# A change to a kernel

A Trainium2 kernel in raw Bass for eight cores. Each change is traced through the code before it is run; then its result is given, and at the end why.

## The inputs

From the reference program:

~~~python
kernel_name = 'mk_seq_postln_d1_jaxref_r4_085bc8'
~~~

The reference program's inputs, by name, type and shape, before any split over the cores:

~~~text
L0_attn_x: float32 [8, 1024, 256]
L0_attn_ln_gamma: float32 [256]
L0_attn_ln_beta: float32 [256]
L0_attn_Wq: float32 [256, 256]
L0_attn_bq: float32 [256]
L0_attn_Wk: float32 [256, 256]
L0_attn_bk: float32 [256]
L0_attn_Wv: float32 [256, 256]
L0_attn_bv: float32 [256]
L0_attn_Wo: float32 [256, 256]
L0_attn_bo: float32 [256]
L0_ffn_W_r: float32 [256, 256]
L0_ffn_W_k: float32 [256, 256]
L0_ffn_W_v: float32 [256, 256]
L0_ffn_mu_r: float32 [256]
L0_ffn_mu_k: float32 [256]
~~~

## The kernel

This version passes the check below. Parts that the changes do not touch are left out, as marked.

~~~python
from contextlib import ExitStack
import concourse.bass as bass
from concourse import mybir
F32 = mybir.dt.float32
F16 = mybir.dt.float16
I32 = mybir.dt.int32
ALU = mybir.AluOpType
ACT = mybir.ActivationFunctionType
AX = mybir.AxisListType
NCORES = 8
P = 128
L, D = 1024, 256
H, DH = 16, 16
HG = 4
NG = H // HG
NT = L // P
CH = 512
CT = CH // P
HALVES = L // CH
KC = D // P
PAIR = DH // 2
ROWS = PAIR * H
FEED = ((0, 2), (2, 4), (4, 6), (6, 7), (7, 8))
FEED_PLACE = ((0, 0), (1, 0), (0, 0), (1, 0), (1, 1))
BEFORE = {2: 0, 3: 1, 4: 1}
NE = len(FEED)
ET = max(t1 - t0 for t0, t1 in FEED)
ST = ET * P
# ... lines 29 to 31 left out
SLOTS = len(QPART)
STACK = SLOTS * DH
SHIFT = 2
HALF = P // 2
PAIRS = H // 2
GP = HG // 2
MROWS = SHIFT * HG
MSCALE = 2.0 ** -14
MASKED, SELECT = -65504.0, 32768.0
TINY = 1e-30
EXPONENT_MASK = 0x7F800000
VW = 32
RING = 4
VECTORS = ("gamma", "beta", "bq", "bk", "bv", "mu_r", "mu_k")
# ... lines 46 to 51 stand in the diff
WARM, WARM_LOADED, WARM_TURNED, WARM_STACKS = 20, 28, 7, 5
EARLY_BANKS = (S1_BANKS[2], ACC, DENSE, S2_BANKS[2], ACC, DENSE, S2_BANKS[2], DENSE)
START = 28.0
EARLY = 3
HUNGRY, STARVED, PATIENCE = 1.1, 0.27, 4.3
FIRST, LAST = ("split", "klow", "qlow", "mload"), ("x2",)
ORDER = {"S": ("12!", "T", "22!", "1!", "2!", "11!", "D!", "P", "12", "D"),
         "P": ("T", "12!", "11!", "P", "22!", "D!", "1!", "12", "D", "2!"),
         "D": ("22!", "D!", "T", "12!", "11!", "1!", "2!", "P", "D", "12")}
def packed(w):
    return [(0, 2), (1, 3)] if w <= CH // 2 else [(0,), (1,), (2,), (3,)]
def first_pass_items(t0, t1):
    out = []
# ... lines 65 to 69 left out
def second_pass_units(t0, t1):
    before, diagonal = list(range(t0)), list(range(t0, t1))
    order = before[:1]
    for j in range(max(t0, t1 - t0)):
        order += diagonal[j:j + 1] + before[1 + j:2 + j]
    return [(j, max(0, j - t0) * P, j >= t0) for j in order]
ITEMS = [first_pass_items(t0, t1) for t0, t1, g in STAGES]
UNITS = [(n, *u) for n, (t0, t1, g) in enumerate(STAGES) for u in second_pass_units(t0, t1)]
WIDTH = [(STAGES[n][1] - STAGES[n][0]) * P - o for n, j, o, _ in UNITS]
FIRST_UNIT = [min(U for U, u in enumerate(UNITS) if u[0] == n) for n in range(NS)]
LAST_UNIT = [max(U for U, u in enumerate(UNITS) if u[0] == n) for n in range(NS)]
DIAGONAL = [U for U, u in enumerate(UNITS) if u[3]]
ENTRIES = [(U, heads) for U in range(len(UNITS)) for heads in packed(WIDTH[U])]
# ... lines 83 to 110 stand in the diff
            (("xk", e), "DVE", 0.38 * tiles), (("kproj", e), "PE", us["PE"]), (("xr", e), "DVE", 0.38 * tiles),
            (("relu", e), "ACT", us["ACT"] + 0.1), (("square", e), "ACT", us["ACT"] + 0.1), (("rproj", e), "PE", us["PE"]),
            (("gate", e), "ACT", us["ACT"] + 0.1), (("kv", e), "PE", us["PE"]), (("ff", e), "DVE", us["DVE"] + 0.1),
            (("z", e), *(("POOL", us["POOL"]) if early else ("DVE", us["DVE"] + 0.1))),
            (("moments2", e), "DVE", 0.5 * tiles), (("rdev2", e), "POOL", 1.4),
            (("ln2", e), *(("ACT", 0.6 * tiles) if early else ("DVE", 0.4 * tiles))), (("out", e), "SP", 0.5)]
    def stage_maximum(n):
        return [(("highest", n), "DVE", 0.2)] * (STAGES[n][0] >= CT) + [
            (("split", n), "POOL", 0.9), (("mturn", n), "PE", 0.1), (("mrow", n), "ACT", 0.1 + 0.12 * (STAGES[n][1] - STAGES[n][0])),
            (("mload", n), "SP", 0.9)]
    landing = {"mload": 2.4, "write": 2.2, "stack": 2.8}
    chains = [[START + 30 + 8 * e, [(("x2", e), "POOL", 1.0 * (FEED[e][1] - FEED[e][0]))]] for e in range(NE)]
    chains += [[START + 4.0, [(("klow", 0), "POOL", 1.3), (("klow", 1), "POOL", 1.3), (("write", "k", 1, 1), "SP", 1.0)]],
# ... lines 124 to 130 left out
        kind = step[0]
# ... lines 132 to 148 left out
    mturn_use, dense_use = {}, {}
    now = START
    for _ in range(200000):
        if not (item < len(items) or piece < len(PIECES) or chains or feed < NE):
            break
        while True:
            able = [c for c in chains if c[1] and c[1][0][1] != "PE" and c[0] <= now and in_turn(c[1][0][0])
                    and (c[1][0][1] != "POOL" or free["POOL"] <= now + 0.1)]
            if not able:
                break
            chain = min(able, key=lambda c: (c[1][0][0][0] in LAST, c[1][0][0][0] not in FIRST, c[0]))
            step, engine, us = chain[1].pop(0)
            ahead.discard(step)
            start = max(free[engine], chain[0])
            free[engine] = start + us
            chain[0] = start + us + (landing.get(step[0], 2.2) if engine == "SP" else 0.15)
            steps.append(step)
            done(step, start, chain[0], chain)
# ... lines 167 to 182 stand in the diff
        first = (item < len(items) and s1_open
                 and all(stacks[u][STAGES[n][2]] <= now for u in range((STAGES[n][1] - 1) // CT + 1)))
        sums = (piece < len(PIECES) and cut.get(PIECES[piece][0], 1e9) <= now
                and (PIECES[piece] != (FIRST_UNIT[UNITS[PIECES[piece][0]][0]], 0) or acc_free <= now))
        U = ENTRIES[entries[entry]][0] if entry < len(ENTRIES) else 0
        second = (entry < len(ENTRIES) and s2_open and shifted[UNITS[U][0]] <= now
                  and (U < RING or LAST_PIECE[U - RING] < piece))
        backlog1, backlog2 = free["DVE"] - now, free["ACT"] - now
        whole1, whole2 = item % 2 == 0, entry % 2 == 0
        both1, both2 = first and whole1 and s1_two, second and whole2 and s2_two
        mixed = first and second
        if mixed and items[item][1] % 2 == entries[entry] % 2:
# ... lines 195 to 212 left out
        if kind_mode != mode:
            at = max(at, max(array) + 0.105)
        mode = kind_mode
        def stream(row, us):
            nonlocal at
            begin = max([at] + (array if row is None else [array[row]]))
            for r in (0, 1) if row is None else (row,):
                array[r] = begin + us
            at = begin + 0.004
            return begin + us
        if pick == "T":
            step = turns[0][1].pop(0)[0]
# ... lines 225 to 232 stand in the diff
                    _, i = items[item]
                    t, half, heads, w, diagonal = ITEMS[n][i]
# ... lines 235 to 241 stand in the diff
                else:
                    U, heads = ENTRIES[entries[entry]]
                    steps.append(("weights", entries[entry]))
                    end = stream(entries[entry] % 2, len(heads) * WIDTH[U] / 2400 + 0.022)
                    free["ACT"] = max(free["ACT"], end + 0.2) + len(heads) * WIDTH[U] / 1200 + 0.05
                    s2_read.append(free["ACT"] + 0.17)
                    entry += 1
                    if entry == len(entries) or ENTRIES[entries[entry]][0] != U:
                        cut[U] = 1e9 if U in DIAGONAL else free["ACT"] + 0.2
                        if U in DIAGONAL:
                            chains.append([free["ACT"] + 0.13, [(("cut", U), "POOL", 0.6)]])
            if len(pick) == 2:
                partner[steps[-2]] = steps[-1]
        elif pick == "P":
            U, k = PIECES[piece]
            steps.append(("pv", U, k))
            end = stream(None, WIDTH[U] / (2 if WIDTH[U] > CH // 2 else 1) * 4 / 2400 + 0.052) + 0.2
            piece += 1
            probs_read.append(end)
            if U == LAST_UNIT[UNITS[U][0]] and piece == LAST_PIECE[U] + 1:
                m = UNITS[U][0]
                chains.append([end, [(("osum", m), "ACT", 0.4), (("oturn", m), "PE", 0.11 * (STAGES[m][1] - STAGES[m][0])),
                                     (("onorm", m), "DVE", 0.5)]])
                acc_free = 1e9
        else:
            chain = fills[0]
            step, _, us = chain[1].pop(0)
# ... lines 269 to 276 stand in the diff
STEPS, PARTNER = attention_order()
# ... lines 278 to 284 stand in the diff
def banks_read(which):
    return {slot: 1 + max(use for s, use in which if s == slot) for slot, _ in which}.items()
def stage_read(n):
    return banks_read([S1_SLOT["max", n, i] for i in range(len(ITEMS[n]))])
def weights_made(U):
    return banks_read([S2_SLOT["weights", i] for i, (V, _) in enumerate(ENTRIES) if V == U])
SECOND_PASS = min(i for i, s in enumerate(STEPS) if s[0] in ("weights", "pv", *READ_BY))
def program(nc, x, vectors, wq, wk, wv, bo, wo, wr, wkk, wvv, cos, sin, out):
    ctx = ExitStack()
    with ctx:
        scope = [ctx]
        def sb(name, shape, dt=F32):
            return scope[-1].enter_context(nc.sbuf_tensor(name, shape, dt))
        def dram(name, shape, dt):
            return nc.dram_tensor(name, shape, dt, kind="Internal").ap()
        def sem(name):
            return ctx.enter_context(nc.semaphore(name))
        banks = [ctx.enter_context(nc.psum_tensor(f"bank{i}", [P, CH], F32)) for i in range(8)]
        q_dram = dram("q_parts", [HALVES, SLOTS, 2, ROWS, CH], F16)
        k_dram = dram("k_parts", [HALVES, SLOTS, 2, ROWS, CH], F16)
        ident = sb("ident", [P, P])
# ... lines 306 to 309 left out
        w_sb = {n: sb(f"w_{n}", [P, KC, D]) for n in weight}
# ... lines 311 to 315 left out
        x_sb = sb("x_sb", [P, NT, D])
# ... lines 317 to 333 left out
        mturn = sb("mturn", [MROWS, 2, CH], F16)
        osum = sb("osum", [P, 2, CH])
        orec = sb("orec", [P, NS, CT * HG])
        y1T = sb("y1T", [P, KC, L + 1])
        NORM0, NORM1, NORM2 = 0, HALVES, HALVES + NE
        stats = sb("stats", [P, HALVES + 2 * NE, CT, 6])
# ... lines 340 to 346 left out
        oattn = sb("oattn", [P, NT, D])
# ... lines 348 to 361 left out
        atT = sb("atT", [P, 2, KC, ST])
        y = sb("y", [P, 2, ET, D])
        y1 = sb("y1", [P, 2, ET, D])
# ... lines 365 to 371 left out
        s_x = [sem(f"x_loaded{i}") for i in range(HALVES + 1)]
        s_vectors, s_bo, s_ones = sem("vectors_loaded"), sem("bo_loaded"), sem("ones_rows_loaded")
        s_w = {n: sem(f"w_{n}_loaded") for n in weight}
        s_table = [sem(f"tables_loaded{u}") for u in range(HALVES)]
        s_written = [sem(f"parts_written{u}") for u in range(HALVES)]
        s_stack = [[sem(f"stack_loaded{u}{g}") for g in range(NG)] for u in range(HALVES)]
        s_mload = [sem(f"max_rows_loaded{n}") for n in range(NS)]
        s_out = [sem(f"out_written{e}") for e in range(NE)]
# ... lines 380 to 382 left out
        s_const, s_ident, s_mask, s_vones = sem("constant_steps"), sem("ident_set"), sem("mask_set"), sem("v_ones_set")
        s_onesrow, s_exponent, s_zero = sem("ones_set"), sem("exponent_set"), sem("zero_set")
        s_maskcopy = sem("mask_copied")
        s_squares, s_boundpart, s_boundsum = sem("weights_squared"), sem("bound_parts"), sem("bound_summed")
        s_bound, s_root, s_scalestep, s_scale = sem("bound_out"), sem("bound_roots"), sem("scale_steps"), sem("scales")
        s_bias, s_biasout, s_doubled, s_x2 = sem("bias_summed"), sem("bias_out"), sem("x_doubled"), sem("x2_made")
        s_stats, s_mv0, s_mv1, s_mv2 = sem("stats"), sem("mean_var0"), sem("mean_var1"), sem("mean_var2")
        s_vare, s_rdev0, s_rdev1, s_rdev2 = sem("var_eps"), sem("rdev0"), sem("rdev1"), sem("rdev2")
        s_xn, s_turned, s_xnT = sem("x_normalised"), sem("x_turned"), sem("xnT_out")
        s_proj = {n: sem(f"{n}_projected") for n in "qk"}
        s_mul = {n: sem(f"{n}_products") for n in "qk"}
        s_rot = {n: sem(f"{n}_rotated") for n in "qk"}
        s_high = {n: sem(f"{n}_high") for n in "qk"}
        s_latetable = sem("late_tables")
        s_halved = sem("vv_halved")
        s_values, s_valuesout = sem("early_values"), sem("early_values_out")
        s_shift, s_negative = sem("norm_shifts"), sem("max_negative")
        s_low = {n: sem(f"{n}_low") for n in "qk"}
        s1_filled = [sem(f"first_scores{s}") for s in range(N1)]
        s1_read = [sem(f"first_scores_read{s}") for s in range(N1)]
        s2_filled = [sem(f"second_scores{s}") for s in range(N2)]
        s2_read = [sem(f"weights_made{s}") for s in range(N2)]
        s_highest, s_mhighpart, s_split = sem("highest"), sem("max_high_part"), sem("max_split")
# ... lines 406 to 411 stand in the diff
            slot, use = S1_SLOT[step]
            return s1_filled[slot], use + 1
        def read(step):
            slot, use = S1_SLOT[step]
# ... lines 416 to 421 stand in the diff
            return bank_of(step)[:, 0:width(step[1]) * KC].rearrange("p (k t) -> p k t", k=KC)
        def projected(n, c):
            return banks[(S1_BANKS if n == "k" else S2_BANKS)[c]]
        def tokens(u):
            return slice(u * CH, (u + 1) * CH)
        def step_tokens(e, shift=0):
            return slice(FEED[e][0] * P + shift, FEED[e][1] * P + shift)
        def step_tiles(e):
            return slice(*FEED[e])
        def tiles_of(e):
            return FEED[e][1] - FEED[e][0]
        def width(e):
            return tiles_of(e) * P
        def tiled(buffer, e):
            b, t = FEED_PLACE[e]
            return buffer[:, b, t:t + tiles_of(e)]
        def turned(buffer, e):
            b, t = FEED_PLACE[e]
            return buffer[:, b, :, t * P:t * P + width(e)]
        with nc.Block() as block:
            @block.sync
            def _(sp):
                def load_weight(n):
                    sp.dma_start(w_sb[n][:, :, :], weight[n].rearrange("(k p) n -> p k n", p=P)).then_inc(s_w[n], 16)
                def load_x(i, t0, t1):
                    sp.dma_start(x_sb[:, t0:t1, :], x[t0 * P:t1 * P].rearrange("(t p) d -> p t d", p=P)).then_inc(s_x[i], 16)
# ... lines 448 to 450 left out
                def write_part(n, u, part):
                    made = (s_high, s_low)[part][n]
                    kept, which = (q_dram, QPART) if n == "q" else (k_dram, KPART)
                    held = [s for s in range(SLOTS) if which[s] == part]
# ... lines 455 to 492 left out
                for step in STEPS:
# ... lines 494 to 498 left out
                    elif kind == "mload":
                        n = step[1]
                        t0, t1, g = STAGES[n]
                        slot, use = S1_SLOT["mturn", n]
                        sp.wait_ge(s1_read[slot], use + 1)
# ... lines 504 to 515 left out
            def _(pool):
                constant = [0]
                def link(ins):
                    constant[0] += 1
                    ins.then_inc(s_const, 1)
                    pool.wait_ge(s_const, constant[0])
                variances = [0]
                def reciprocal_deviation(norm, i, tiles, moments, done):
                    n = norm + i
                    pool.wait_ge(moments, i + 1)
# ... lines 526 to 585 left out
                pool.memset(y1T[:, :, 0:1], 0.0).then_inc(s_zero, 1)
                pool.wait_ge(s_w["vv"], 16)
                pool.tensor_scalar(w_sb["vv"][:, :, :], w_sb["vv"][:, :, :], 0.5, 1.0, ALU.mult, ALU.mult).then_inc(s_halved, 1)
                for step in STEPS:
                    kind = step[0]
                    if kind == "cut":
                        U = step[1]
                        for slot, number in weights_made(U):
                            pool.wait_ge(s2_read[slot], number)
# ... lines 595 to 607 left out
                    elif kind == "split":
                        n = step[1]
                        t0, t1, g = STAGES[n]
# ... lines 611 to 613 left out
                        else:
                            for slot, number in stage_read(n):
                                pool.wait_ge(s1_read[slot], number)
# ... lines 617 to 628 left out
                    elif kind == "z" and step[1] < EARLY:
                        e = step[1]
                        pool.wait_ge(*read(("kv", e)))
                        pool.tensor_tensor(tiled(z, e), tiled(z, e), tiled(y1, e), ALU.add).then_inc(s_z[e], 1)
                    elif kind == "x2":
# ... lines 634 to 639 left out
                        pool.tensor_tensor(tokens_e, tokens_e, bias[:, :].unsqueeze(1).to_broadcast([P, tiles_of(e), D]),
                                           ALU.add).then_inc(s_x2, 1)
                    elif kind == "dx" and step[1] < EARLY:
                        e = step[1]
                        pool.wait_ge(*read(("yturn", e)))
                        pool.wait_ge(s_zero, 1)
                        if e in BEFORE:
                            pool.wait_ge(s_xr, BEFORE[e] + 1)
# ... lines 648 to 650 left out
            def _(dve):
                counted = [0]
                def moments(norm, i, src, tiles, done):
                    n = norm + i
                    for t in range(tiles):
                        ins = dve.bn_stats(stats[:, n, t, :], src[:, t, :])
                    counted[0] += 1
                    ins.then_inc(s_stats, 1)
                    dve.wait_ge(s_stats, counted[0])
                    for t in range(tiles):
                        ins = dve.bn_aggr(mv[:, n, t, :], stats[:, n, t, :])
                    ins.then_inc(done, 1)
                def normalise(norm, i, src, dst, tiles, moments_done, rdev_done, done):
                    n = norm + i
                    dve.wait_ge(moments_done, i + 1)
                    dve.wait_ge(rdev_done, i + 1)
                    for t in range(tiles):
                        ins = dve.tensor_scalar(dst[:, t, :], src[:, t, :], mv[:, n, t, 0:1], rdev[:, n, t:t + 1],
                                                ALU.subtract, ALU.mult)
                    ins.then_inc(done, 1)
                def products(n, u, c):
                    bank = projected(n, c)
                    b = col[:, BQ if n == "q" else BK, c:c + 1]
                    dve.wait_ge(s_proj[n], 2 * u + c + 1)
                    for table, dst in ((late_cos[n] if u else cos_sb[:, tokens(u)], mulc),
                                       (late_sin[n] if u else sin_sb[:, tokens(u)], muls)):
                        ins = dve.scalar_tensor_tensor(out=dst[:, c, :], in0=bank[:, :], scalar=b, in1=table[:, :],
                                                       op0=ALU.add, op1=ALU.mult)
                    ins.then_inc(s_mul[n], 1)
# ... lines 680 to 738 left out
                for step in STEPS:
                    kind = step[0]
                    if kind == "max":
                        n, i = step[1:]
                        t0, t1, g = STAGES[n]
                        t, half, heads, w, diagonal = ITEMS[n][i]
                        slot, use = S1_SLOT[step]
                        bank = banks[S1_BANKS[slot]]
# ... lines 747 to 749 left out
                        tiles, number = t1 - t0, len(heads)
                        at = (heads[0] % 2 * GP + heads[0] // 2) * tiles + t - t0
                        dve.tensor_reduce(mx[:, n % 2, half, at:at + tiles * (number - 1) + 1:tiles],
                                          bank[:, 0:number * w].rearrange("p (h w) -> p h w", h=number), AX.X, ALU.max)\
                           .then_inc(s1_read[slot], 1)
                    elif kind == "highest":
                        n = step[1]
                        t0, t1, g = STAGES[n]
                        m = HG * (t1 - t0)
                        for slot, number in stage_read(n):
                            dve.wait_ge(s1_read[slot], number)
# ... lines 761 to 764 left out
                    elif kind == "onorm":
                        n = step[1]
                        t0, t1, g = STAGES[n]
                        tiles = t1 - t0
                        dve.wait_ge(*filled(("oturn", n)))
                        by_query = bank_of(("oturn", n))[:, 0:tiles * P].rearrange("p (t h w) -> p t h w", h=HG, w=VW)
                        reciprocal = orec[:, n, 0:tiles * HG].rearrange("p (t h) -> p t h", h=HG)
                        dve.reciprocal(reciprocal, by_query[:, :, :, DH]).then_inc(s_orec, 1)
                        dve.wait_ge(s_orec, n + 1)
                        dve.tensor_tensor(oattn[:, t0:t1, g * HG * DH:(g + 1) * HG * DH]
                                          .rearrange("p t (h d) -> p t h d", h=HG), by_query[:, :, :, 0:DH],
                                          reciprocal.unsqueeze(3).to_broadcast([P, tiles, HG, DH]), ALU.mult)\
                           .then_inc(s1_read[S1_SLOT["oturn", n][0]], 1)
                    elif kind == "y":
                        e = step[1]
                        dve.wait_ge(*filled(("oproj", e)))
                        dve.wait_ge(s_x2, e + 1)
                        if e in BEFORE:
                            dve.wait_ge(s_y1[BEFORE[e]], 1)
                        dve.tensor_tensor(tiled(y, e), x_sb[:, step_tiles(e), :], rows(("oproj", e)), ALU.add)\
# ... lines 785 to 798 stand in the diff
                        dve.wait_ge(s_xr, BEFORE[e] + 1)
                        dve.tensor_tensor(turned(dx, e), y1T[:, :, step_tokens(e, 1)],
                                          y1T[:, :, step_tokens(e)], ALU.subtract).then_inc(s_dx[e], 1)
                    elif kind in ("xk", "xr"):
                        e = step[1]
                        dst, mu, used, made = (xk, MU_K, "kproj", s_xk) if kind == "xk" else (xr, MU_R, "rproj", s_xr)
                        dve.wait_ge(s_dx[e], 1)
                        if e in BEFORE:
                            dve.wait_ge(*filled((used, BEFORE[e])))
                        for k in range(KC):
                            ins = dve.scalar_tensor_tensor(out=turned(dst, e)[:, k, :], in0=turned(dx, e)[:, k, :],
                                                           scalar=col[:, mu, k:k + 1], in1=y1T[:, k, step_tokens(e)],
                                                           op0=ALU.mult, op1=ALU.add)
                        ins.then_inc(made, 1)
                    elif kind == "ff":
                        e = step[1]
                        dve.wait_ge(*filled(("kv", e)))
                        dve.wait_ge(*read(("rproj", e)))
                        if e in BEFORE:
                            dve.wait_ge(s_zo[BEFORE[e]], 1)
                        dve.scalar_tensor_tensor(out=tiled(z, e), in0=tiled(r_sb, e), scalar=1.0,
                                                 in1=rows(("kv", e)), op0=ALU.add, op1=ALU.mult)\
                           .then_inc(s1_read[S1_SLOT["kv", e][0]], 1)
                    elif kind == "z" and step[1] >= EARLY:
                        e = step[1]
                        dve.wait_ge(*read(("kv", e)))
                        dve.tensor_tensor(tiled(z, e), tiled(z, e), tiled(y1, e), ALU.add).then_inc(s_z[e], 1)
# ... lines 826 to 829 left out
                    elif kind == "ln2" and step[1] >= EARLY:
                        e = step[1]
                        if e in BEFORE:
                            dve.wait_ge(s_out[BEFORE[e]], 16)
                        normalise(NORM2, e, tiled(z, e), tiled(zo, e), tiles_of(e), s_mv2, s_rdev2, s_zo[e])
            @block.scalar
            def _(act):
# ... lines 837 to 841 left out
                def normalise(norm, i, src, dst, tiles, shifts, done):
                    n = norm + i
                    act.wait_ge(s_shift, shifts)
                    for t in range(tiles):
                        ins = act.activation(dst[:, t, :], src[:, t, :], ACT.Identity, bias=shift[:, n, t:t + 1],
                                             scale=rdev[:, n, t:t + 1])
                    ins.then_inc(done, 1)
# ... lines 849 to 853 left out
                def high(n, u):
                    sigma = 1.0 if u else scale[:, 0:1] if n == "q" else scale[:, 1:2]
                    act.wait_ge(s_scale, 1)
                    for c in range(2):
                        act.wait_ge(s_rot[n], 2 * u + c + 1)
                        act.activation(parts[n][:, u, 0, c], rot[n][:, c, :], ACT.Identity, scale=sigma).then_inc(s_high[n], 1)
                def values_out(t):
                    act.wait_ge(s_values, t + 1)
                    act.activation(v_pad[:, t, :, 0:DH], banks[EARLY_BANKS[t]][:, 0:D].rearrange("p (h d) -> p h d", h=H),
                                   ACT.Identity).then_inc(s_valuesout, 1)
# ... lines 864 to 880 left out
                act.activation(bias[:, :], banks[S2_BANKS[2]][:, 0:D], ACT.Identity).then_inc(s_biasout, 1)
# ... lines 882 to 891 left out
                for step in STEPS:
                    kind = step[0]
                    if kind == "weights":
# ... lines 895 to 901 left out
                        act.activation(probs[:, U % RING, heads[0]:heads[-1] + 1:2, 0:w],
                                       banks[S2_BANKS[slot]][:, 0:w * len(heads)]
                                       .rearrange("p (h t) -> p h t", h=len(heads)), ACT.Exp).then_inc(s2_read[slot], 1)
                    elif kind == "ln1" and step[1] < EARLY:
                        e = step[1]
                        act.wait_ge(s_rdev1, e + 1)
                        if e in BEFORE:
                            act.wait_ge(s_z[BEFORE[e]], 1)
                            act.wait_ge(*filled(("yturn", BEFORE[e])))
                        normalise(NORM1, e, tiled(y, e), tiled(y1, e), tiles_of(e), shifts_made["rdev1", e], s_y1[e])
                    elif kind == "ln2" and step[1] < EARLY:
                        e = step[1]
                        act.wait_ge(s_rdev2, e + 1)
                        if e in BEFORE:
                            act.wait_ge(s_out[BEFORE[e]], 16)
                        normalise(NORM2, e, tiled(z, e), tiled(zo, e), tiles_of(e), shifts_made["rdev2", e], s_zo[e])
                    elif kind == "mrow":
                        n = step[1]
                        w = (STAGES[n][1] - STAGES[n][0]) * P
                        slot, use = S1_SLOT["mturn", n]
                        act.wait_ge(s1_filled[slot], use + 1)
                        if n >= 2:
                            act.wait_ge(s_mload[n - 2], MLOADED)
                        act.activation(mturn[:, n % 2, 0:w], banks[S1_BANKS[slot]][0:MROWS, 0:w // 2].bitcast(F16),
                                       ACT.Identity).then_inc(s1_read[slot], 1)
                    elif kind == "osum":
                        n = step[1]
                        w = (STAGES[n][1] - STAGES[n][0]) * P
                        act.wait_ge(s_pv, LAST_PIECE[LAST_UNIT[n]] + 1)
# ... lines 931 to 936 stand in the diff
                        if e == 0:
                            act.wait_ge(s_written[1], WRITTEN)
                            act.wait_ge(s_values, NT)
                        if e in BEFORE:
                            act.wait_ge(*filled(("oproj", BEFORE[e])))
                        act.activation(turned(atT, e), turned_rows(("aturn", e)), ACT.Identity)\
                           .then_inc(s1_read[S1_SLOT["aturn", e][0]], 1)
                    elif kind == "y1T":
                        e = step[1]
                        act.wait_ge(*filled(("yturn", e)))
                        act.activation(y1T[:, :, step_tokens(e, 1)], turned_rows(("yturn", e)), ACT.Identity)\
                           .then_inc(s1_read[S1_SLOT["yturn", e][0]], 1)
                    elif kind == "relu":
                        e = step[1]
                        act.wait_ge(*filled(("kproj", e)))
                        if e in BEFORE:
                            act.wait_ge(*filled(("kv", BEFORE[e])))
                        act.activation(turned(ka, e), turned_rows(("kproj", e)), ACT.Relu)\
                           .then_inc(s1_read[S1_SLOT["kproj", e][0]], 1)
                    elif kind == "square":
                        e = step[1]
                        act.wait_ge(*read(("kproj", e)))
                        act.activation(turned(ka, e), turned(ka, e), ACT.Square).then_inc(s_ka, 1)
                    elif kind == "gate":
                        e = step[1]
                        act.wait_ge(*filled(("rproj", e)))
                        if e in BEFORE:
                            act.wait_ge(*read(("kv", BEFORE[e])))
                        act.activation(tiled(r_sb, e), rows(("rproj", e)), ACT.Tanh, scale=0.5)\
                           .then_inc(s1_read[S1_SLOT["rproj", e][0]], 1)
            @block.tensor
            def _(pe):
                def turn(u):
                    pe.wait_ge(s_xn, u + 1)
                    for k in range(KC):
                        for t in range(CT):
                            ins = pe.transpose(banks[(ACC, DENSE)[k]][:, t * P:(t + 1) * P], xn[:, t, k * P:(k + 1) * P], ident[:, :])
                        ins.then_inc(s_turned, 1)
                def project(n, u, c):
                    bank = projected(n, c)
                    for k in range(KC):
                        ins = pe.matmul(bank[:, :], w_sb[n][:, k, c * P:(c + 1) * P], xnT[:, u, k, :],
                                        start=(k == 0), stop=(k == KC - 1))
                    ins.then_inc(s_proj[n], 1)
                def rows_times(bank, src, w, tiles=ET):
                    for t in range(tiles):
                        for k in range(KC):
                            ins = pe.matmul(bank[:, t * D:(t + 1) * D], src[:, k, t * P:(t + 1) * P], w_sb[w][:, k, :],
                                            start=(k == 0), stop=(k == KC - 1))
                    return ins
                def values(t):
# ... lines 988 to 992 left out
                    rows_times(banks[b], xnT[:, u, :, at * P:(at + 1) * P], "v", 1).then_inc(s_values, 1)
# ... lines 994 to 1041 left out
                def opened(step):
                    slot, use = S1_SLOT[step]
                    if use:
                        pe.wait_ge(s1_read[slot], use)
                    return bank_of(step)
                def fill_done(step):
                    return s1_filled[S1_SLOT[step][0]]
                stacks, masked = set(), []
                def open_scores(step):
                    if step[0] == "max":
# ... lines 1052 to 1063 left out
                        if use:
                            pe.wait_ge(s1_read[slot], use)
                    else:
# ... lines 1067 to 1077 left out
                        if use:
                            pe.wait_ge(s2_read[slot], use)
# ... lines 1080 to 1084 left out
                def first_scores(step, k):
# ... lines 1086 to 1089 left out
                    if k < number:
                        pair = STAGES[n][2] * GP + heads[k] // 2
                        ins = pe.matmul(banks[S1_BANKS[slot]][:, k * w:(k + 1) * w],
# ... lines 1093 to 1095 left out
                    else:
                        j = k - number
                        area = banks[S1_BANKS[slot]][:, 0:number * w].rearrange("p (h w) -> p h w", h=number)
                        ins = pe.matmul(area[:, :, w - P + j * HALF:w], mask[base:base + HALF, 0, j, :],
# ... lines 1100 to 1102 left out
                    if k == matmuls(step) - 1:
                        ins.then_inc(s1_filled[slot], 1)
                def second_scores(step, k):
# ... lines 1106 to 1108 left out
                    t0, t1, g = STAGES[n]
# ... lines 1110 to 1112 left out
                    ins = pe.matmul(banks[S2_BANKS[slot]][:, k * w:(k + 1) * w],
                                    k_st[base:base + STACK + SHIFT, pair, j * P:(j + 1) * P],
                                    q_st[base:base + STACK + SHIFT, pair, t0 * P + o:t1 * P], start=True, stop=True)
                    if k == len(heads) - 1:
                        ins.then_inc(s2_filled[slot], 1)
# ... lines 1118 to 1120 left out
                def keep_awake():
                    for base, bank in ((0, S2_BANKS[2]), (HALF, ACC)):
                        ins = pe.matmul(banks[bank][:, :], q_st[base:base + STACK, 0, 0:P], k_st[base:base + STACK, 0, 0:CH],
                                        start=True, stop=True, skip_group_check=True)
                        if bank != ACC:
                            ins.then_inc(s_awake, 1)
                            awake[0] += 1
                begun = set()
                for step in STEPS:
# ... lines 1130 to 1146 left out
                    elif kind == "mturn":
# ... lines 1148 to 1150 left out
                        pe.wait_ge(s1_read[slot], use)
                        for t in range(STAGES[n][1] - STAGES[n][0]):
                            ins = pe.transpose(banks[S1_BANKS[slot]][0:MROWS, t * P // 2:(t + 1) * P // 2].bitcast(F16),
                                               mparts[:, t * MROWS:(t + 1) * MROWS], ident16[:, :])
                        ins.then_inc(s1_filled[slot], 1)
                    elif kind == "pv":
# ... lines 1157 to 1164 left out
                        if part == 0:
                            pe.wait_ge(s_valuesout, j + 1)
                            for slot, made in weights_made(U):
                                pe.wait_ge(s2_read[slot], made)
                            if diagonal:
                                pe.wait_ge(s_cut, DIAGONAL.index(U) + 1)
                        for h in range(HG):
                            ins = pe.matmul(banks[ACC][VW * h:VW * (h + 1), o + part * w:o + (part + 1) * w],
                                            v_pad[:, j, g * HG + h, :], probs[:, U % RING, h, part * w:(part + 1) * w],
                                            start=first, stop=U == LAST_UNIT[n], skip_group_check=True)
                        ins.then_inc(s_pv, 1)
                    elif kind == "oturn":
                        n = step[1]
                        pe.wait_ge(s_osum, n + 1)
                        bank = opened(step)
                        for t in range(STAGES[n][1] - STAGES[n][0]):
                            ins = pe.transpose(bank[:, t * P:(t + 1) * P], osum[:, n % 2, t * P:(t + 1) * P], ident[:, :])
                        ins.then_inc(fill_done(step), 1)
                    elif kind == "aturn":
                        e = step[1]
                        for n in range(READY[e] + 1):
# ... lines 1186 to 1196 stand in the diff
                        rows_times(opened(step), turned(atT, e), "o", tiles_of(e)).then_inc(fill_done(step), 1)
                    elif kind == "yturn":
                        e = step[1]
                        pe.wait_ge(s_y1[e], 1)
                        bank = opened(step)
                        for k in range(KC):
                            for t in range(tiles_of(e)):
                                at = k * width(e) + t * P
                                ins = pe.transpose(bank[:, at:at + P], tiled(y1, e)[:, t, k * P:(k + 1) * P], ident[:, :])
                        ins.then_inc(fill_done(step), 1)
                    elif kind == "kproj":
                        e = step[1]
                        pe.wait_ge(s_xk, e + 1)
                        pe.wait_ge(s_w["kk"], 16)
                        bank = opened(step)
                        for m in range(KC):
                            for k in range(KC):
                                ins = pe.matmul(bank[:, m * width(e):(m + 1) * width(e)], w_sb["kk"][:, k, m * P:(m + 1) * P],
                                                turned(xk, e)[:, k, :], start=(k == 0), stop=(k == KC - 1))
                        ins.then_inc(fill_done(step), 1)
                    elif kind == "rproj":
# ... lines 1218 to 1220 left out
                        rows_times(opened(step), turned(xr, e), "r", tiles_of(e)).then_inc(fill_done(step), 1)
                    elif kind == "kv":
# ... lines 1223 to 1225 left out
                        rows_times(opened(step), turned(ka, e), "vv", tiles_of(e)).then_inc(fill_done(step), 1)
# ... lines 1227 to 1261 left out
~~~

## The check

Each version is built for the chip and then run in the instruction-level simulator with its race detector on. The run must end, and the outputs must be finite and agree with the reference within bounds. A version can fail by a data race, a semaphore race, a deadlock, NaN or inf, wrong values, a read of memory that it has not written, or a refusal by the build. The simulator fills memory that was never written with NaN and refuses most reads of bytes that still belong to an earlier tile.

## Change 1, to the kernel above

~~~diff
--- before.py
+++ after.py
@@ -46,6 +46,7 @@
 GAMMA, BETA, BQ, BK, BV, MU_R, MU_K = range(len(VECTORS))
 S1_BANKS, S2_BANKS, ACC, DENSE = (0, 1, 2, 7), (3, 4, 5), 6, 7
 N1, N2 = len(S1_BANKS), len(S2_BANKS)
+HELD = N1 - 1
 STAGES = [(t0, t1, g) for t0, t1 in ((0, CT), (CT, CT + ET), (CT + ET, NT)) for g in range(NG)]
 NS = len(STAGES)
 HALF_STAGES = sum(t0 < CT for t0, t1, g in STAGES)
@@ -83,28 +84,42 @@
 PIECES = [(U, k) for U in range(len(UNITS)) for k in range(2 if WIDTH[U] > CH // 2 else 1)]
 LAST_PIECE = [max(i for i, p in enumerate(PIECES) if p[0] == U) for U in range(len(UNITS))]
 READY = [max(n for n, (t0, t1, g) in enumerate(STAGES) if t0 < FEED[e][1] <= t1) for e in range(NE)]
-READ_BY = {"oturn": "onorm", "aturn": "atT", "oproj": "y", "yturn": "y1T", "kproj": "relu", "rproj": "gate",
+LAST_TILES = NE - EARLY
+FIRST_LAST = FEED[EARLY][0]
+READ_BY = {"aturn0": "atT0", "oturn": "onorm", "aturn": "atT", "oproj": "y", "yturn": "y1T", "kproj": "relu", "rproj": "gate",
            "kv": "ff"}
+EARLY_HEADS = [n for n, (t0, t1, g) in enumerate(STAGES) if t0 == FIRST_LAST and g < NG // 2]
+def rotates(step):
+    return step[0] in ("max", "mturn", *READ_BY) and not (step[0] == "oproj" and step[1] >= EARLY)
 def attention_order():
     steps, partner = [], {}
     issue, mode, array = START, "S", [START, START]
     free = dict.fromkeys(("DVE", "ACT", "POOL", "SP"), START)
     stacks = [[START + 1.0 * g for g in range(NG)], [1e9] * NG]
     shifted, normed = [1e9] * NS, [1e9] * NS
-    s1_read, s2_read = [], []
+    s1_read, s1_slot, s2_read = [START] * N1, -1, []
+    half_begun, half_done = False, False
+    def next_slot(slot):
+        slot = (slot + 1) % N1
+        return (slot + 1) % N1 if slot == HELD and item == len(items) else slot
     cut, probs_read, acc_free = {}, [], START
     items = [(n, i) for n in range(NS) for i in range(len(ITEMS[n]))]
     entries = list(range(len(ENTRIES)))
     item, entry, piece, feed = 0, 0, 0, 0
     ahead = set()
+    early_heads = [(("aturn0", EARLY), "PE", 0.11 * LAST_TILES), (("atT0", EARLY), "ACT", 0.4),
+                   (("oproj0", EARLY), "PE", 0.44 * 2 * LAST_TILES)]
     def feed_forward(e):
         tiles = FEED[e][1] - FEED[e][0]
         wide = {"PE": 0.88, "ACT": 0.21, "DVE": 0.27, "POOL": 0.52}
         us = {k: v * tiles for k, v in wide.items()}
         early = e < EARLY
-        return [
-            (("aturn", e), "PE", 0.22 * tiles), (("atT", e), "ACT", us["ACT"] + 0.1), (("oproj", e), "PE", us["PE"]),
-            (("y", e), "DVE", us["DVE"] + 0.1), (("moments1", e), "DVE", 0.5 * tiles), (("rdev1", e), "POOL", 1.4),
+        begin = [(("aturn", e), "PE", 0.22 * tiles), (("atT", e), "ACT", us["ACT"] + 0.1), (("oproj", e), "PE", us["PE"]),
+                 (("y", e), "DVE", us["DVE"] + 0.1)]
+        if not early:
+            begin = [(("aturn", e), "PE", 0.11 * tiles), (("atT", e), "ACT", 0.25), (("oproj", e), "PE", 0.44 * tiles)]
+        return begin + [
+            (("moments1", e), "DVE", 0.5 * tiles), (("rdev1", e), "POOL", 1.4),
             (("ln1", e), *(("ACT", 0.6 * tiles) if early else ("DVE", 0.4 * tiles))),
             (("yturn", e), "PE", 0.22 * tiles), (("y1T", e), "ACT", us["ACT"] + 0.1),
             (("dx", e), *(("POOL", us["POOL"]) if early else ("DVE", us["DVE"] + 0.1))),
@@ -167,16 +182,21 @@
             if step[0] == "osum":
                 acc_free = chain[0]
         chains = [c for c in chains if c[1]]
-        if feed < NE and normed[READY[feed]] <= now and not any(c[1][-1][0] == ("out", BEFORE.get(feed)) for c in chains):
+        if not half_begun and item == len(items) and feed > 1 and ("oproj", 1) not in ahead and all(
+                normed[n] <= now for n in EARLY_HEADS):
+            chains.append([now, early_heads])
+            half_begun = True
+        if feed < NE and normed[READY[feed]] <= now and (feed < EARLY or half_done) and not any(c[1][-1][0] == ("out", BEFORE.get(feed)) for c in chains):
             chains.append([now, feed_forward(feed)])
             ahead |= {step for step, *_ in chains[-1][1]}
             feed += 1
         waiting = [c for c in chains if c[1][0][1] == "PE" and c[0] <= now and in_turn(c[1][0][0])]
         turns = [c for c in waiting if c[1][0][0][0] == "mturn"]
-        fills = [c for c in waiting if c[1][0][0][0] != "mturn"]
+        fills = [c for c in waiting if c[1][0][0][0] != "mturn" and (c[1][0][0][0] != "oproj0" or s1_read[HELD] <= now)]
         fills.sort(key=lambda c: (c[1][0][0][0] != "oturn", c[0]))
-        s1_open = len(s1_read) < N1 or s1_read[-N1] <= now
-        s1_two = len(s1_read) < N1 - 1 or s1_read[1 - N1] <= now
+        slot = next_slot(s1_slot)
+        s1_open = s1_read[slot] <= now
+        s1_two = s1_read[next_slot(slot)] <= now
         s2_open = len(s2_read) < N2 or s2_read[-N2] <= now
         s2_two = len(s2_read) < N2 - 1 or s2_read[1 - N2] <= now
         n = items[item][0] if item < len(items) else 0
@@ -225,8 +245,8 @@
             steps.append(step)
             end = stream(None, 0.06 * (STAGES[step[1]][1] - STAGES[step[1]][0])) + 0.2
             turns[0][0] = end
-            mturn_use[step[1]] = len(s1_read)
-            s1_read.append(1e9)
+            s1_slot = mturn_use[step[1]] = next_slot(s1_slot)
+            s1_read[s1_slot] = 1e9
         elif kind_mode == "S":
             for which in pick:
                 if which == "1":
@@ -235,7 +255,8 @@
                     steps.append(("max", n, i))
                     end = stream(i % 2, len(heads) * (w + diagonal * 192) / 2400 + 0.022)
                     free["DVE"] = max(free["DVE"], end + 0.2) + len(heads) * w / 960 + 0.068
-                    s1_read.append(free["DVE"] + 0.15)
+                    s1_slot = next_slot(s1_slot)
+                    s1_read[s1_slot] = free["DVE"] + 0.15
                     item += 1
                     if item == len(items) or items[item][0] != n:
                         chains.append([free["DVE"] + 0.12, stage_maximum(n)])
@@ -269,8 +290,10 @@
             ahead.discard(step)
             steps.append(step)
             chain[0] = stream(None, us) + 0.2
-            dense_use[step] = len(s1_read)
-            s1_read.append(1e9)
+            if rotates(step):
+                s1_slot = dense_use[step] = next_slot(s1_slot)
+                s1_read[s1_slot] = 1e9
+            half_done = half_done or step[0] == "oproj0"
         issue = at
         now = max(now, at, min(array) - 0.05)
     return steps, partner
@@ -278,7 +301,18 @@
 def slots(kinds, number):
     which = [s for s in STEPS if s[0] in kinds]
     return {s: (k % number, k // number) for k, s in enumerate(which)}
-S1_SLOT = slots(("max", "mturn", *READ_BY), N1)
+def rotation():
+    last = max(i for i, s in enumerate(STEPS) if s[0] == "max")
+    out, uses, slot = {}, [0] * N1, -1
+    for i, s in enumerate(STEPS):
+        if rotates(s):
+            slot = (slot + 1) % N1
+            if slot == HELD and i > last:
+                slot = (slot + 1) % N1
+            out[s] = slot, uses[slot]
+            uses[slot] += 1
+    return out, uses[HELD]
+S1_SLOT, HELD_USES = rotation()
 S2_SLOT = slots(("weights",), N2)
 FIRST_MAX = {n: next(s for s in STEPS if s[0] == "max" and s[1] == n) for n in range(NS)}
 FIRST_WEIGHTS = next(s for s in STEPS if s[0] == "weights")
@@ -406,6 +440,7 @@
         s_awake = sem("kept_awake")
         s_cut, s_pv = sem("diagonal_cut"), sem("values_summed")
         s_osum, s_orec, s_onorm = sem("sums_out"), sem("sums_reciprocal"), sem("attention_normalised")
+        s_held = sem("last_projections")
         s_xk, s_xr, s_ka = sem("xk"), sem("xr"), sem("ka")
         s_y1, s_dx, s_z, s_zo = ([sem(f"{n}{e}") for e in range(NE)] for n in ("y1", "dx", "z", "zo"))
         def filled(step):
@@ -416,6 +451,10 @@
             return s1_read[slot], use + 1
         def bank_of(step):
             return banks[S1_BANKS[S1_SLOT[step][0]]]
+        held = banks[S1_BANKS[HELD]][:, :].rearrange("p (t d) -> p t d", d=D)
+        def held_tile(e):
+            t = FEED[e][0] - FIRST_LAST
+            return held[:, t:t + 1, :]
         def rows(step):
             return bank_of(step)[:, 0:width(step[1]) * KC].rearrange("p (t d) -> p t d", d=D)
         def turned_rows(step):
@@ -785,14 +824,17 @@
                            .then_inc(s1_read[S1_SLOT["oproj", e][0]], 1)
                     elif kind == "moments1":
                         e = step[1]
-                        dve.wait_ge(*read(("oproj", e)))
-                        moments(NORM1, e, tiled(y, e), tiles_of(e), s_mv1)
+                        if e < EARLY:
+                            dve.wait_ge(*read(("oproj", e)))
+                        else:
+                            dve.wait_ge(s_held, LAST_TILES)
+                        moments(NORM1, e, tiled(y, e) if e < EARLY else held_tile(e), tiles_of(e), s_mv1)
                     elif kind == "ln1" and step[1] >= EARLY:
                         e = step[1]
                         if e in BEFORE:
                             dve.wait_ge(s_z[BEFORE[e]], 1)
                             dve.wait_ge(*filled(("yturn", BEFORE[e])))
-                        normalise(NORM1, e, tiled(y, e), tiled(y1, e), tiles_of(e), s_mv1, s_rdev1, s_y1[e])
+                        normalise(NORM1, e, held_tile(e), tiled(y1, e), tiles_of(e), s_mv1, s_rdev1, s_y1[e])
                     elif kind == "dx" and step[1] >= EARLY:
                         e = step[1]
                         dve.wait_ge(*read(("yturn", e)))
@@ -931,6 +973,16 @@
                         if n >= 2:
                             act.wait_ge(*filled(("oturn", n - 2)))
                         act.activation(osum[:, n % 2, 0:w], banks[ACC][:, 0:w], ACT.Identity).then_inc(s_osum, 1)
+                    elif kind == "atT0":
+                        act.wait_ge(*filled(("aturn0", EARLY)))
+                        act.wait_ge(*filled(("oproj", BEFORE[EARLY])))
+                        act.activation(atT[:, 1, 0, 0:LAST_TILES * P], bank_of(("aturn0", EARLY))[:, 0:LAST_TILES * P], ACT.Identity)\
+                           .then_inc(s1_read[S1_SLOT["aturn0", EARLY][0]], 1)
+                    elif kind == "atT" and step[1] >= EARLY:
+                        e = step[1]
+                        act.wait_ge(*filled(("aturn", e)))
+                        act.activation(turned(atT, e)[:, 1, :], bank_of(("aturn", e))[:, 0:P], ACT.Identity)\
+                           .then_inc(s1_read[S1_SLOT["aturn", e][0]], 1)
                     elif kind == "atT":
                         e = step[1]
                         act.wait_ge(*filled(("aturn", e)))
@@ -1186,11 +1238,37 @@
                             if STAGES[n][0] <= FEED[e][0] < STAGES[n][1]:
                                 pe.wait_ge(*read(("oturn", n)))
                         bank = opened(step)
+                        if e >= EARLY:
+                            pe.transpose(bank[:, 0:P], oattn[:, FEED[e][0], P:2 * P], ident[:, :]).then_inc(fill_done(step), 1)
+                            continue
                         for k in range(KC):
                             for t in range(tiles_of(e)):
                                 at = k * width(e) + t * P
                                 ins = pe.transpose(bank[:, at:at + P], oattn[:, FEED[e][0] + t, k * P:(k + 1) * P], ident[:, :])
                         ins.then_inc(fill_done(step), 1)
+                    elif kind == "aturn0":
+                        for n in EARLY_HEADS:
+                            pe.wait_ge(*read(("oturn", n)))
+                        bank = opened(step)
+                        for t in range(LAST_TILES):
+                            ins = pe.transpose(bank[:, t * P:(t + 1) * P], oattn[:, FIRST_LAST + t, 0:P], ident[:, :])
+                        ins.then_inc(fill_done(step), 1)
+                    elif kind == "oproj0":
+                        if HELD_USES:
+                            pe.wait_ge(s1_read[HELD], HELD_USES)
+                        pe.wait_ge(s_x2, NE)
+                        for t in range(LAST_TILES):
+                            pe.matmul(held[:, t, :], ident[:, :], x_sb[:, FIRST_LAST + t, :], start=(t == 0), stop=False,
+                                      skip_group_check=True)
+                        pe.wait_ge(*read(("aturn0", EARLY)))
+                        for t in range(LAST_TILES):
+                            pe.matmul(held[:, t, :], atT[:, 1, 0, t * P:(t + 1) * P], w_sb["o"][:, 0, :], start=False, stop=False,
+                                      skip_group_check=True)
+                    elif kind == "oproj" and step[1] >= EARLY:
+                        e = step[1]
+                        pe.wait_ge(*read(("aturn", e)))
+                        pe.matmul(held[:, FEED[e][0] - FIRST_LAST, :], turned(atT, e)[:, 1, :], w_sb["o"][:, 1, :], start=False,
+                                  stop=True, skip_group_check=True).then_inc(s_held, 1)
                     elif kind == "oproj":
                         e = step[1]
                         pe.wait_ge(*read(("aturn", e)))
~~~

### Trace

1. Hunks in order.
 - `HELD = N1 - 1` names slot 3 of `S1_BANKS = (0, 1, 2, 7)`, so bank 7.
 - `READ_BY` gains `aturn0`/`atT0`; `EARLY_HEADS` and `rotates` are new.
 - The planner holds `s1_read` per slot, skips HELD once every max item is issued, and adds the chain `aturn0`, `atT0`, `oproj0`.
 - Chains 3 and 4 lose `y` and get half-size openings.
 - `rotation()` replaces `slots(...)` for `S1_SLOT`.
 - `s_held`, `held` and `held_tile` are new.
 - DVE: `moments1` and `ln1` read `held` for e >= 3.
 - ACT: `atT0` and a half-size `atT`.
 - PE: half-size `aturn`, `aturn0`, `oproj0`, and `oproj` into `held`.

2. Constants. NE=5 and EARLY=3 give LAST_TILES=2; FIRST_LAST=`FEED[3][0]`=6. ET=2, so STAGES are (0,4), (4,6), (6,8), each with g=0..3, and n=0..11. EARLY_HEADS is n=8,9 (t0=6, g=0,1). Each stage writes 64 columns of `oattn`, so stages 8 and 9 fill columns 0..127, exactly `oattn[:, FIRST_LAST + t, 0:P]`. Columns 128..255 come from n=10,11. The k=0/k=1 split is right.

3. Does `rotation()` agree with the planner? In the plan, the last max takes its slot before `item += 1`, so it may use HELD; in `rotation()` it has i == last, and `i > last` is false. Every later rotating step skips slot 3 in both. `oproj` 3 and 4 are excluded by `rotates` and so is `oproj0`, which is not in READ_BY. Uses are counted per slot, so `use + 1` still means one increment per reader. After a skip, 2 goes to 0, and the per-slot counts stay consecutive.

4. Is bank 7 free when `oproj0` writes it? `pe.wait_ge(s1_read[HELD], HELD_USES)` waits for every user's reader. The planner starts the early chain only with `item == len(items)`, so no max can follow and take bank 7. `keep_awake` writes banks 5 and 6, scores in the second pass use 3, 4, 5, and `pv` uses 6. No printed writer of bank 7 but `oproj` 3 and 4 remains after `oproj0`.

5. Accumulation bits. The trips are: t=0, `start=(t == 0)` true, columns 0..255; t=1, start false, columns 256..511. The Trainium skill's PSUM page says a first matmul clears the bits of the whole 2 KiB bank, and a later matmul overwrites where the bit is clear. So t=1 overwrites stale data with x of tile 7. Then k=0 adds onto both, and k=1 adds per tile. No further start clears the bank, because intervening transposes go to other banks. `ident.T @ x` is x, so each half is x + attention @ wo, the sum that `y` made. Both halves together are 2 KiB, within one bank.

6. Operands. `atT[:, 1, 0, t*P:(t+1)*P]` is [128,128], `w_sb["o"][:, 0, :]` is [128,256], and the output is [128,256]. For e=3, `turned(atT, 3)[:, 1, :]` is atT[:,1,1,0:128]; for e=4, FEED_PLACE (1,1) gives 128:256. `FEED[4][0] - FIRST_LAST` is 1. All are legal and match the writes of `atT0` and `atT`.

7. Does `atT0` overwrite what `oproj` 1 still reads? e=1 sits in place (1,0), columns 0..255 of both k. ACT waits `filled(("oproj", BEFORE[EARLY]))` with BEFORE[3]=1, and `oproj` 1 still rotates, so the name exists. The half-size `atT` carries no such wait, but it runs on ACT behind `atT0`, since chains 3 and 4 need `half_done`. The wait at `atT0` covers it.

8. Is `x_sb` final when PE reads it? Formerly DVE waited `s_x2 >= e + 1`; now PE waits `s_x2 >= NE`, all five. Could an `x2` stand behind Pool work that needs later PE work? The x2 chains become able by START + 32 + 28 = 62 at most (30 + 8·4). The first pass has 36 tile pairs × 16 heads × 128 columns = 73,728 columns of DVE reduction, at 960 per microsecond about 77. The early chain starts only after that, so `x2` 4 almost surely precedes `oproj0` in STEPS.

9. The sharpest question is `dve.wait_ge(s_held, LAST_TILES)`: `moments1` 3 waits for `oproj` 4 also, although the planner models it after `oproj` 3 only. If PE met `yturn` 3 before `oproj` 4, the two would wait for ever. READY[3] and READY[4] are both 11, and BEFORE is 1 for both, so the second chain opens one planner trip after the first. `aturn` 4 can then go on PE while `atT` 3 runs (0.25), and `oproj` 4 becomes ready a fraction of a microsecond behind `oproj` 3. `yturn` 3 needs moments (0.5), rdev1 (1.4) and ln1 (0.4) first. For a cycle, an `oproj` 4 predecessor would have to depend on a DVE step listed after `moments1` 3; its chain is PE and ACT only. The body of `in_turn` is left out, but the printed times put `oproj` 4 first by a wide margin.

10. Does the joint wait also protect the bank? It makes DVE read bank 7 only after both tiles are written, so no PE write meets a DVE read. `s_held` is raised only by PE, once per tile, reaching 2.

11. Waits removed with `y`: it held `s_y1[1]` to reuse buffer `y`, which chains 3 and 4 no longer touch. `ln1` writes `y1` and still waits `s_z[1]` and `filled(yturn, 1)`. `normalise` waits `s_mv1` and `s_rdev1`. `held_tile(e)` is [P,1,D], indexed with t=0, as tiles_of is 1. One PSUM tensor input with SBUF pointer scalars is legal for VectorE.

12. Ordering of the transposes: `aturn0` waits `read(("oturn", n))` for 8 and 9, which `onorm` raises on its final multiply. `oproj0` waits `read(("aturn0", EARLY))`, which `atT0` increments once. `aturn` 3 keeps its waits on 8..11. The `continue` leaves only the rest of that branch as printed.

13. Weighing: the riskiest access is DVE reading `held` in `moments1`, closed by `s_held` at 2; the remaining doubt is the step order around `oproj` 4 and the unseen planner helpers. Bits, slots, buffer reuse and arithmetic all close. The forecast is a pass.

Verdict before the run: it passes the check (chance of passing: 83 in 100).

### Result

The version passed the check.

## Why change 1 passed

A near version failed with a data race:

~~~text
PsumBankConflict: PSUM bank conflict (core 0): DVE READ(bank7) and the earlier PE WRITE(bank7) both use PSUM bank 7, partitions 0-31, and nothing orders them: the earlier instruction is PE instruction #1290 and engine DVE is only synchronized with PE instructions through #1289.
Prior Instruction I-3994 :  PE Matmult wait:S[first_scores_read1]>=52 out=[dt.float32@bank7_set+256:[[512, 128], [1, 256]]] in=[dt.float32@w_o_set+256:[[512, 128], [1, 256]], dt.float32@atT_set+896:[[1024, 128], [1, 128]]] start_tensor_calc=False stop_tensor_calc=True tile_size=(128, 128) tile_position=(0, 0)  update:S[last_projections]++1
[cut]
~~~

From that version to this one:

~~~diff
--- before.py
+++ after.py
@@ -828,5 +828,5 @@
                             dve.wait_ge(*read(("oproj", e)))
                         else:
-                            dve.wait_ge(s_held, e - EARLY + 1)
+                            dve.wait_ge(s_held, LAST_TILES)
                         moments(NORM1, e, tiled(y, e) if e < EARLY else held_tile(e), tiles_of(e), s_mv1)
                     elif kind == "ln1" and step[1] >= EARLY:
~~~

The weak point is bank 7, which holds both of the last tiles. PE writes tile 6 into columns 0 to 255 and tile 7 into 256 to 511, while `moments1` reads tile 6 from the same bank. Disjoint columns give no protection: the Trainium skill's PSUM page has a PE write and a VectorE read of one bank and quadrant collide whatever the address. `dve.wait_ge(s_held, LAST_TILES)` keeps this right. `s_held` rises once per tile, so DVE reads only after both `oproj` matmuls, and no later PE write to bank 7 is printed.

The near version waited `s_held, e - EARLY + 1`, which is 1 for e=3. Its message names that gap: the unordered write is PE #1290, into `bank7_set+256` from `atT_set+896` (512 + 256 + 128, tile 7's half of `atT`), incrementing `last_projections`. DVE was synchronised only through #1289, likely tile 6's matmul. The reading instruction is not printed; it is likely `moments1` for e=3. The deciding rule is the skill page's bank rule, which the message's check enforces.

On a chip. No chip run of this version is shown, and a pass in the simulator leaves that open.

The trace in hindsight. The forecast was right, and steps 9 and 10 decided it: the joint wait closes the bank conflict and does not deadlock.

Step 8 is false: "START + 32 + 28 = 62 at most". With START 28.0, `START + 30 + 8 * e` at e=4 is 90. Its 77 µs of DVE reduction counts from START too, so about 105 against 90; the order still holds. That count leans on `first_pass_items`, partly left out.

Step 9's "its chain is PE and ACT only" is too strong: `aturn` 4 also waits for `onorm` of stages 8 to 11 on DVE, and through `opened` for the last reader of its slot, which may be a DVE step. `aturn` 3 needs the same `onorm` steps, so they stand before `moments1` 3 and make no cycle. For the rest, step 9's order rested on planner timing and the unseen `in_turn`. The run settles that no cycle arose, and the adjacent numbers #1289 and #1290 likely show the two `oproj` matmuls side by side in the near version.

To carry over. When two tiles accumulate in one PSUM bank and quadrant and another engine reads the first, check that its wait covers the last PE write to the bank, or that the later write waits for the read; and where its wait covers that write, that this write does not itself depend on a step that the waiting engine runs after that wait.
